# First full version of a hand-synchronised macaron block: eight routed FFN passes and four gated-scan mixers interleaved over 67 slots on five engines

A Trainium2 kernel in raw Bass, reviewed for correctness before it was run.

## The reference

~~~python
import numpy as np
import jax
import jax.numpy as jnp
def _softmax(x, axis=-1):
    return jax.nn.softmax(x, axis=axis)
def _gelu(x):
    return jax.nn.gelu(x, approximate=True)
def _silu(x):
    return jax.nn.silu(x)
def _sigmoid(x):
    return jax.nn.sigmoid(x)
def _layernorm(x, axis=-1, eps=1e-05):
    m = jnp.mean(x, axis=axis, keepdims=True)
    v = jnp.var(x, axis=axis, keepdims=True)
    return (x - m) / jnp.sqrt(v + eps)
def _scatter_add(tgt, idx, src, axis=0):
    return tgt.at[idx].add(src)
def _segment_sum(src, seg, n):
    return jax.ops.segment_sum(src, seg, n)
kernel_name = 'mk_macaron_d1_jaxref_r8_39bb2c'
def setup_inputs(seed: int=0):
    np.random.seed(seed)
    _w = jnp.asarray
    def _L0_attn_setup():
        import jax, jax.numpy as jnp
        import numpy as np
        CHUNK = 32
        ROPE_BASE = 10000.0
        EPS = 1e-06
        def _rmsnorm(x, scale):
            xf = x.astype(jnp.float32)
            rms = jax.lax.rsqrt(jnp.mean(xf * xf, axis=-1, keepdims=True) + EPS)
            out = scale.astype(jnp.float32) * (xf * rms)
            return jnp.clip(out, -60000.0, 60000.0).astype(x.dtype)
        def _rope(v, N, d_head, dtype):
            half = d_head // 2
            inv_freq = 1.0 / ROPE_BASE ** (jnp.arange(0, d_head, 2, dtype=jnp.float32) / d_head)
            freqs = jnp.arange(N, dtype=jnp.float32)[:, None] * inv_freq[None, :]
            cos = jnp.cos(freqs).astype(dtype)[None, :, None, :]
            sin = jnp.sin(freqs).astype(dtype)[None, :, None, :]
            v1, v2 = (v[..., :half], v[..., half:])
            return jnp.concatenate([v1 * cos - v2 * sin, v1 * sin + v2 * cos], axis=-1)
        key = jax.random.key(seed)
        ks = jax.random.split(key, 8)
        B, N, D, H, K = (4, 1024, 128, 16, 4)
        x = jax.random.normal(ks[0], (B, N, D), dtype=jnp.float32)
        norm_scale = jnp.ones((D,), dtype=jnp.float32)
        conv_w = jax.random.normal(ks[1], (D, 1, K), dtype=jnp.float32) * 0.2
        conv_b = jax.random.normal(ks[2], (D,), dtype=jnp.float32) * 0.02
        in_proj_w = jax.random.normal(ks[3], (D, 3 * D), dtype=jnp.float32) * 0.02
        dt_bias = jax.random.normal(ks[4], (D,), dtype=jnp.float32) * 0.5
        head_mix = jnp.eye(H, dtype=jnp.float32) + 0.02 * jax.random.normal(ks[5], (H, H), dtype=jnp.float32)
        out_proj_w = jax.random.normal(ks[6], (D, D), dtype=jnp.float32) * 0.02
        return {'x': x, 'norm_scale': norm_scale, 'conv_w': conv_w, 'conv_b': conv_b, 'in_proj_w': in_proj_w, 'dt_bias': dt_bias, 'head_mix': head_mix, 'out_proj_w': out_proj_w}
    _L0_attn_in = _L0_attn_setup()
    def _L0_ffn_setup():
        import jax, jax.numpy as jnp
        import numpy as np
        B, T, H = (8, 256, 128)
        F = 512
        E = 8
        TOP_K = 2
        key = jax.random.key(seed)
        ks = jax.random.split(key, 6)
        s_h = 1.0 / np.sqrt(H)
        s_f = 1.0 / np.sqrt(F)
        return {'hidden_states': jax.random.normal(ks[0], (B, T, H), dtype=jnp.float32), 'gate_w': jax.random.uniform(ks[1], (H, E), minval=-s_h, maxval=s_h, dtype=jnp.float32), 'w1': jax.random.uniform(ks[2], (E, H, F), minval=-s_h, maxval=s_h, dtype=jnp.float32), 'b1': jax.random.uniform(ks[3], (E, F), minval=-s_h, maxval=s_h, dtype=jnp.float32), 'w2': jax.random.uniform(ks[4], (E, F, H), minval=-s_f, maxval=s_f, dtype=jnp.float32), 'b2': jax.random.uniform(ks[5], (E, H), minval=-s_f, maxval=s_f, dtype=jnp.float32)}
    _L0_ffn_in = _L0_ffn_setup()
    _d = {'L0_attn_x': _L0_attn_in['x'], 'L0_attn_norm_scale': _L0_attn_in['norm_scale'], 'L0_attn_conv_w': _L0_attn_in['conv_w'], 'L0_attn_conv_b': _L0_attn_in['conv_b'], 'L0_attn_in_proj_w': _L0_attn_in['in_proj_w'], 'L0_attn_dt_bias': _L0_attn_in['dt_bias'], 'L0_attn_head_mix': _L0_attn_in['head_mix'], 'L0_attn_out_proj_w': _L0_attn_in['out_proj_w'], 'L0_ffn_gate_w': _L0_ffn_in['gate_w'], 'L0_ffn_w1': _L0_ffn_in['w1'], 'L0_ffn_b1': _L0_ffn_in['b1'], 'L0_ffn_w2': _L0_ffn_in['w2'], 'L0_ffn_b2': _L0_ffn_in['b2']}
    _x0 = _d['L0_attn_x']
    _d['L0_attn_x'] = jax.random.normal(jax.random.fold_in(jax.random.key(seed), 1), (4, 1024, 128), dtype=_x0.dtype)
    del _x0
    return _d
def reference(L0_attn_x, L0_attn_norm_scale, L0_attn_conv_w, L0_attn_conv_b, L0_attn_in_proj_w, L0_attn_dt_bias, L0_attn_head_mix, L0_attn_out_proj_w, L0_ffn_gate_w, L0_ffn_w1, L0_ffn_b1, L0_ffn_w2, L0_ffn_b2):
    def _L0_attn_ref(x, norm_scale, conv_w, conv_b, in_proj_w, dt_bias, head_mix, out_proj_w):
        import jax, jax.numpy as jnp
        import numpy as np
        CHUNK = 32
        ROPE_BASE = 10000.0
        EPS = 1e-06
        def _rmsnorm(x, scale):
            xf = x.astype(jnp.float32)
            rms = jax.lax.rsqrt(jnp.mean(xf * xf, axis=-1, keepdims=True) + EPS)
            out = scale.astype(jnp.float32) * (xf * rms)
            return jnp.clip(out, -60000.0, 60000.0).astype(x.dtype)
        def _rope(v, N, d_head, dtype):
            half = d_head // 2
            inv_freq = 1.0 / ROPE_BASE ** (jnp.arange(0, d_head, 2, dtype=jnp.float32) / d_head)
            freqs = jnp.arange(N, dtype=jnp.float32)[:, None] * inv_freq[None, :]
            cos = jnp.cos(freqs).astype(dtype)[None, :, None, :]
            sin = jnp.sin(freqs).astype(dtype)[None, :, None, :]
            v1, v2 = (v[..., :half], v[..., half:])
            return jnp.concatenate([v1 * cos - v2 * sin, v1 * sin + v2 * cos], axis=-1)
        residual = x
        B, N, D = x.shape
        H = head_mix.shape[0]
        d_head = D // H
        xn = _rmsnorm(x, norm_scale)
        K = conv_w.shape[-1]
        xc = jax.lax.conv_general_dilated(xn.transpose(0, 2, 1), conv_w, window_strides=(1,), padding=[(K - 1, 0)], feature_group_count=D, dimension_numbers=('NCH', 'OIH', 'NCH'))
        xc = (xc + conv_b[None, :, None]).transpose(0, 2, 1)
        xc = xc * jax.nn.sigmoid(xc)
        fused = xc @ in_proj_w
        dt_raw, v, gate_raw = jnp.split(fused, 3, axis=-1)
        dt = jnp.clip(jax.nn.softplus(dt_raw.astype(jnp.float32) + dt_bias.astype(jnp.float32)), 0.001, 2.0).astype(dt_raw.dtype)
        gate = jax.nn.sigmoid(gate_raw)
        log_alpha = -dt.astype(jnp.float32)
        v_rot = _rope(v.reshape(B, N, H, d_head), N, d_head, x.dtype).reshape(B, N, D)
        v_in = (v_rot * dt).astype(jnp.float32)
        pad = -N % CHUNK
        if pad:
            v_in = jnp.pad(v_in, ((0, 0), (0, pad), (0, 0)))
            log_alpha = jnp.pad(log_alpha, ((0, 0), (0, pad), (0, 0)))
        Np = N + pad
        nc = Np // CHUNK
        v_ch = v_in.reshape(B, nc, CHUNK, D)
        la_ch = log_alpha.reshape(B, nc, CHUNK, D)
        L = jnp.clip(jnp.cumsum(la_ch, axis=2), -20.0, 0.0)
        L_max = jnp.max(L, axis=2, keepdims=True)
        L_st = L - L_max
        cum_scaled = jnp.cumsum(jnp.exp(-L_st) * v_ch, axis=2)
        chunk_out = jnp.exp(L_st) * cum_scaled
        if nc > 1:
            bdecay = L[:, :, -1, :]
            bout = chunk_out[:, :, -1, :]
            cum_decay = jnp.clip(jnp.cumsum(bdecay, axis=1), -80.0, 0.0)
            stab = jnp.max(cum_decay, axis=1, keepdims=True)
            ncd = jnp.clip(cum_decay - stab, -20.0, 0.0)
            seeds = bout * jnp.exp(-ncd)
            shifted = jnp.pad(seeds[:, :-1], ((0, 0), (1, 0), (0, 0)))
            carries = jnp.cumsum(shifted, axis=1) * jnp.exp(ncd)
            final = chunk_out + carries[:, :, None, :] * jnp.exp(L)
        else:
            final = chunk_out
        final = final.astype(x.dtype).reshape(B, Np, D)[:, :N, :]
        v_mix = jnp.einsum('bnhd,hm->bnmd', final.reshape(B, N, H, d_head), head_mix)
        final = v_mix.reshape(B, N, D)
        out = final * gate @ out_proj_w
        return residual + out
    def _L0_ffn_ref(hidden_states, gate_w, w1, b1, w2, b2):
        import jax, jax.numpy as jnp
        import numpy as np
        B, T, H = (8, 256, 128)
        F = 512
        E = 8
        TOP_K = 2
        b, t, h = hidden_states.shape
        seq_rep = hidden_states.mean(axis=1)
        router_logits = seq_rep @ gate_w
        probs = jax.nn.softmax(router_logits.astype(jnp.float32), axis=-1)
        top_w, top_i = jax.lax.top_k(probs, TOP_K)
        top_w = top_w / top_w.sum(axis=-1, keepdims=True)
        top_w = top_w.astype(hidden_states.dtype)
        combine = jnp.zeros((b, E), dtype=hidden_states.dtype)
        combine = combine.at[jnp.arange(b)[:, None], top_i].set(top_w)
        out = jnp.zeros_like(hidden_states)
        for e in range(E):
            hmid = jax.nn.gelu(jnp.einsum('bth,hf->btf', hidden_states, w1[e]) + b1[e], approximate=False)
            y = jnp.einsum('btf,fh->bth', hmid, w2[e]) + b2[e]
            out = out + combine[:, e][:, None, None] * y
        return out
    x = L0_attn_x
    x = x + 0.5 * _L0_ffn_ref(_layernorm(x, axis=-1), L0_ffn_gate_w, L0_ffn_w1, L0_ffn_b1, L0_ffn_w2, L0_ffn_b2)
    x = x + _L0_attn_ref(_layernorm(x, axis=-1), L0_attn_norm_scale, L0_attn_conv_w, L0_attn_conv_b, L0_attn_in_proj_w, L0_attn_dt_bias, L0_attn_head_mix, L0_attn_out_proj_w)
    x = x + 0.5 * _L0_ffn_ref(_layernorm(x, axis=-1), L0_ffn_gate_w, L0_ffn_w1, L0_ffn_b1, L0_ffn_w2, L0_ffn_b2)
    return x
_drawn_inputs = setup_inputs
def setup_inputs(seed=0):
    import zlib
    import numpy as np
    out = dict(_drawn_inputs(seed))
    spreads = {'L0_attn_norm_scale': (1.0, 0.6)}
    factors = {'L0_attn_conv_w': 8.0,
     'L0_attn_conv_b': 8.0,
     'L0_attn_in_proj_w': 8.0,
     'L0_attn_dt_bias': 8.0,
     'L0_attn_head_mix': 8.0,
     'L0_attn_out_proj_w': 8.0,
     'L0_ffn_b1': 2.847}
    for name, (base, spread) in spreads.items():
        noise = np.random.default_rng([zlib.crc32(name.encode()), seed]).standard_normal(out[name].shape)
        drawn = base * np.exp(spread * noise) if base else spread * noise
        out[name] = jnp.asarray(drawn.astype(out[name].dtype))
    for name, factor in factors.items():
        out[name] = (out[name] * factor).astype(out[name].dtype)
    return out
~~~

## The kernel

A first version; none has passed the check yet.

The kernel runs the whole layer (half FFN, mixer, half FFN) in one raw Bass program, with x resident in SBUF and explicit semaphores. Each FFN pass covers one batch row: it routes to two experts, loads only those weights, and pipelines up-projection, Gelu and down-projection over eight slots. The preparation of the next pass and the mixer of an earlier row are placed at fixed slot offsets, so that PE, ACT, DVE and Pool fill each other's gaps. The chunked decay recurrence becomes three `tensor_tensor_scan` calls, and sigmoid is written through tanh with the factors of 0.5 folded into the projections.

~~~python
from contextlib import ExitStack
import concourse.bass as bass
from concourse import mybir
ALU = mybir.AluOpType
ACT = mybir.ActivationFunctionType
F32 = mybir.dt.float32
U32 = mybir.dt.uint32
AX_X = mybir.AxisListType.X
P = 128
HALF = 512
CHUNK = 32
LN_EPS, RMS_EPS = 1e-5, 1e-6
XN_MAX = 60000.0
DT_MIN, DT_MAX = 0.001, 2.0
DECAY_MAX, CUM_DECAY_MAX = 20.0, 80.0
LAG = 1
POST = 1
MIX_NORM = 4
MIX_DT, MIX_V, MIX_VS, MIX_GATE = 7, 8, 9, 10
MIX_HEADS = 12
MIX_OUT = 14
PRE_NORM, PRE_ROUTE = 2, 3
def macaron_kernel(nc, x, wpack, gate_w, proj, vecs, rope, out):
    B, N, D = x.shape
    E = gate_w.shape[1]
    F = (wpack.shape[2] - 1) // (2 + 1 / P)
    F = int(round(F))
    FT = F // P
    NT = N // P
    NCH = N // CHUNK
    TOP = 2
    SLOTS = TOP * FT
    PASSES = 2 * B
    PACK = wpack.shape[2]
    W2_AT, B1_AT, B2_AT = F, 2 * F, 2 * F + FT
    HBUF = 4
    assert D == P and N == 2 * HALF and PACK == 2 * F + FT + 1
    H = vecs.shape[1] - 4 - 3
    DH = D // H
    with ExitStack() as ctx:
        def sb(name, shape, dt=F32):
            return ctx.enter_context(nc.sbuf_tensor(name, shape, dt))
        def sem(name):
            return ctx.enter_context(nc.semaphore(name))
        hid_ps = ctx.enter_context(nc.psum_tensor("hid_ps", [P, 2, N], F32))
        y_ps = ctx.enter_context(nc.psum_tensor("y_ps", [P, N], F32))
        aux_ps = ctx.enter_context(nc.psum_tensor("aux_ps", [P, N], F32))
        xt = sb("xt", [P, B, NT, D])
        ident = sb("ident", [P, P])
        ones = sb("ones", [P, P])
        neg_half = sb("neg_half", [P, NT])
        gate_sb = sb("gate_sb", [P, E])
        proj_sb = sb("proj_sb", [P, 5, P])
        vec_sb = sb("vec_sb", [P, 7 + H])
        conv_w, conv_b = vec_sb[:, 0:4], vec_sb[:, 4:5]
        dt_bias, norm_scale, mix_col = vec_sb[:, 5:6], vec_sb[:, 6:7], vec_sb[:, 7:7 + H]
        rope_sb = sb("rope_sb", [P, 2, N])
        head_eye = sb("head_eye", [P, DH])
        mix_sb = sb("mix_sb", [P, H, DH])
        in_chunk = sb("in_chunk", [P, N])
        cum_cap = sb("cum_cap", [P, NCH])
        w_sb = sb("w_sb", [P, 2, TOP, PACK])
        f_stat = sb("f_stat", [P, NT, 6])
        f_mv = sb("f_mv", [P, NT, 2])
        f_ve = sb("f_ve", [P, NT])
        f_rstd = sb("f_rstd", [P, NT])
        f_tok = sb("f_tok", [P, NT, D])
        zt = sb("zt", [P, 2, N])
        zsum = sb("zsum", [P, 1])
        zsum_wide = sb("zsum_wide", [P, P])
        logit = sb("logit", [P, E])
        top_v = sb("top_v", [P, 8])
        top_i = sb("top_i", [P, 8], U32)
        top_d = sb("top_d", [P, 1])
        top_t = sb("top_t", [P, 1])
        coef = sb("coef", [P, 2, TOP])
        bias2a = sb("bias2a", [P, 1])
        bias2 = sb("bias2", [P, 2, 1])
        hid = sb("hid", [P, HBUF, N])
        yt = sb("yt", [P, N])
        m_stat = sb("m_stat", [P, NT, 6])
        m_mv = sb("m_mv", [P, NT, 2])
        m_ve = sb("m_ve", [P, NT])
        m_rstd = sb("m_rstd", [P, NT])
        m_sq = sb("m_sq", [P, NT])
        m_ms = sb("m_ms", [P, NT])
        m_rms = sb("m_rms", [P, NT])
        m_h = sb("m_h", [P, NT, D])
        m_tok = sb("m_tok", [P, NT, D])
        PAD = 3
        xs = sb("xs", [P, PAD + N])
        xc = sb("xc", [P, N])
        xc_tanh = sb("xc_tanh", [P, N])
        silu = sb("silu", [P, N])
        dt_e = sb("dt_e", [P, N])
        dt_raw = sb("dt_raw", [P, N])
        dt_t = sb("dt_t", [P, N])
        decay = sb("decay", [P, N])
        dstep = sb("dstep", [P, N])
        alpha = sb("alpha", [P, N])
        small = sb("small", [P, 2, NCH])
        small_e = sb("small_e", [P, 2, NCH])
        cumd = sb("cumd", [P, NCH])
        ncd = sb("ncd", [P, NCH])
        carry = sb("carry", [P, NCH])
        carry_p = sb("carry_p", [P, NCH])
        va = sb("va", [P, N])
        vb = sb("vb", [P, N])
        vr = sb("vr", [P, N])
        u = sb("u", [P, N])
        local = sb("local", [P, N])
        final = sb("final", [P, N])
        gate_t = sb("gate_t", [P, N])
        gated = sb("gated", [P, N])
        def first_of(t):
            return t[:, :].rearrange("p (c t) -> p c t", t=CHUNK)[:, :, 0]
        def last_of(t):
            return t[:, :].rearrange("p (c t) -> p c t", t=CHUNK)[:, :, CHUNK - 1]
        x_in = [sem(f"x_in{b}") for b in range(B)]
        proj_in, rope_in, small_in = sem("proj_in"), sem("rope_in"), sem("small_in")
        w_in = [sem(f"w_in{i}") for i in range(2)]
        out_done = sem("out_done")
        made_ident, made_const, made_proj, made_mix = (
            sem("made_ident"), sem("made_const"), sem("made_proj"), sem("made_mix"))
        f_stats_step, f_aggr_done = sem("f_stats_step"), sem("f_aggr_done")
        f_var_eps, f_rstd_done, f_norm_done = sem("f_var_eps"), sem("f_rstd_done"), sem("f_norm_done")
        f_turned, zt_ready, zsum_ready, zwide_ready = (
            sem("f_turned"), sem("zt_ready"), sem("zsum_ready"), sem("zwide_ready"))
        logits_up, logits_read, top_ready = sem("logits_up"), sem("logits_read"), sem("top_ready")
        index_ready, diff_ready, tanh_ready, coef_ready = (
            sem("index_ready"), sem("diff_ready"), sem("tanh_ready"), sem("coef_ready"))
        bias2a_ready, bias2_ready, w2_scaled = sem("bias2a_ready"), sem("bias2_ready"), sem("w2_scaled")
        hid_up, hid_ready, hid_used = sem("hid_up"), sem("hid_ready"), sem("hid_used")
        yt_ready, y_turned, x_updated = sem("yt_ready"), sem("y_turned"), sem("x_updated")
        m_stats_step, m_aggr_done, m_pool_step = sem("m_stats_step"), sem("m_aggr_done"), sem("m_pool_step")
        m_h_done, m_norm_done, x_plus_h = sem("m_h_done"), sem("m_norm_done"), sem("x_plus_h")
        m_turned, xs_ready, xs_clipped, conv_step = (
            sem("m_turned"), sem("xs_ready"), sem("xs_clipped"), sem("conv_step"))
        silu_tanh, silu_done = sem("silu_tanh"), sem("silu_done")
        dt_up, dt_exp, dt_ln, dt_done = sem("dt_up"), sem("dt_exp"), sem("dt_ln"), sem("dt_done")
        decay_sum, decay_done, dstep_done, first_done = (
            sem("decay_sum"), sem("decay_done"), sem("dstep_done"), sem("first_done"))
        cumd_done, ncd_done, small_done = sem("cumd_done"), sem("ncd_done"), sem("small_done")
        alpha_exp, small_exp, alpha_done = sem("alpha_exp"), sem("small_exp"), sem("alpha_done")
        v_up, v_cos, vs_up, v_sin, v_rot, u_ready = (
            sem("v_up"), sem("v_cos"), sem("vs_up"), sem("v_sin"), sem("v_rot"), sem("u_ready"))
        local_done, carry_done, carry_scaled, u_seeded, final_done = (
            sem("local_done"), sem("carry_done"), sem("carry_scaled"), sem("u_seeded"), sem("final_done"))
        gate_up, gate_tanh, heads_up, gated_done, out_up, x_mixed = (
            sem("gate_up"), sem("gate_tanh"), sem("heads_up"), sem("gated_done"), sem("out_up"), sem("x_mixed"))
        LAST = PASSES * SLOTS + LAG + POST + 1
        def after_pass(slot, offset):
            q, r = divmod(slot - offset, SLOTS)
            return [q - 1] if r == 0 and 1 <= q <= PASSES else []
        def mixer_at(slot, offset):
            return [b for b in after_pass(slot, offset) if b < B]
        def before_pass(slot, offset):
            q, r = divmod(slot - offset, SLOTS)
            return [q + 1] if r == 0 and 0 <= q < PASSES - 1 else []
        block = ctx.enter_context(nc.Block())
        @block.sync
        def _(sp):
            def load_x(b):
                sp.dma_start(xt[:, b, :, :], x[b].rearrange("(t p) d -> p t d", p=P)).then_inc(x_in[b], 16)
            def load_experts(q):
                if q >= 2:
                    sp.wait_ge(hid_used, SLOTS * (q - 1))
                    sp.wait_ge(bias2_ready, q - 1)
                sp.wait_ge(index_ready, q + 1)
                for k in range(TOP):
                    e = sp.value_load(top_i[0:1, k:k + 1], min_val=0, max_val=E - 1)
                    src = wpack[bass.ds(e, 1), :, :].rearrange("e p n -> p (e n)")
                    sp.dma_start(w_sb[:, q % 2, k, :], src).then_inc(w_in[q % 2], 16)
            load_x(0)
            sp.dma_start(gate_sb[:, :], gate_w).then_inc(small_in, 16)
            sp.dma_start(vec_sb[:, :], vecs).then_inc(small_in, 16)
            load_x(1)
            load_experts(0)
            load_x(2)
            load_x(3)
            for slot in range(LAST):
                for q in after_pass(slot, POST + 1):
                    if q >= B:
                        sp.wait_ge(x_updated, q + 1)
                        sp.dma_start(out[q - B].rearrange("(t p) d -> p t d", p=P),
                                     xt[:, q - B, :, :]).then_inc(out_done, 16)
                for q in before_pass(slot, PRE_ROUTE):
                    load_experts(q)
            sp.wait_ge(out_done, 16 * B)
        @block.gpsimd
        def _(pool):
            pool.dma_start(proj_sb[:, :, :], proj.rearrange("p (k n) -> p k n", n=P)).then_inc(proj_in, 16)
            pool.dma_start(rope_sb[:, :, :], rope.rearrange("k p n -> p k n")).then_inc(rope_in, 16)
            nc.gpsimd.memset(ident[:, :], 0.0).then_inc(made_ident, 1)
            pool.wait_ge(made_ident, 1)
            nc.gpsimd.affine_select(out=ident[:, :], in_=ident[:, :], compare_op=ALU.not_equal, fill=1.0,
                                    base=0, pattern=[[-1, P]], channel_multiplier=1).then_inc(made_ident, 1)
            nc.gpsimd.memset(neg_half[:, :], -0.5).then_inc(made_const, 1)
            nc.gpsimd.memset(ones[:, :], 1.0).then_inc(made_const, 1)
            nc.gpsimd.memset(xs[:, 0:PAD], 0.0).then_inc(made_const, 1)
            nc.gpsimd.memset(dstep[:, 0:1], 0.0).then_inc(made_const, 1)
            nc.gpsimd.memset(small[:, 1, 0:1], 0.0).then_inc(made_const, 1)
            nc.gpsimd.memset(cum_cap[:, :], CUM_DECAY_MAX).then_inc(made_const, 1)
            def pass_rstd(q):
                pool.wait_ge(f_aggr_done, NT * (q + 1))
                if q:
                    pool.wait_ge(f_norm_done, NT * q)
                nc.gpsimd.tensor_scalar(f_ve[:, :], f_mv[:, :, 1], LN_EPS, None, ALU.add).then_inc(f_var_eps, 1)
                pool.wait_ge(f_var_eps, q + 1)
                nc.gpsimd.tensor_tensor(f_rstd[:, :], f_ve[:, :], neg_half[:, :], ALU.pow).then_inc(f_rstd_done, 1)
            def scale_w2(q):
                pool.wait_ge(w_in[q % 2], 16 * TOP * (q // 2 + 1))
                pool.wait_ge(coef_ready, TOP * (q + 1))
                for k in range(TOP):
                    w2 = w_sb[:, q % 2, k, W2_AT:W2_AT + F]
                    nc.gpsimd.tensor_scalar(w2, w2, coef[:, q % 2, k:k + 1], None, ALU.mult).then_inc(w2_scaled, 1)
            STEPS = 6
            def mixer_rms(b):
                n = STEPS * b
                pool.wait_ge(m_aggr_done, NT * (b + 1))
                if b:
                    pool.wait_ge(m_norm_done, NT * b)
                nc.gpsimd.tensor_scalar(m_ve[:, :], m_mv[:, :, 1], LN_EPS, None, ALU.add).then_inc(m_pool_step, 1)
                pool.wait_ge(m_pool_step, n + 1)
                nc.gpsimd.tensor_tensor(m_rstd[:, :], m_ve[:, :], neg_half[:, :], ALU.pow).then_inc(m_pool_step, 1)
                pool.wait_ge(m_pool_step, n + 2)
                nc.gpsimd.tensor_tensor(m_sq[:, :], m_rstd[:, :], m_rstd[:, :], ALU.mult).then_inc(m_pool_step, 1)
                pool.wait_ge(m_pool_step, n + 3)
                nc.gpsimd.tensor_tensor(m_ms[:, :], m_sq[:, :], m_mv[:, :, 1], ALU.mult).then_inc(m_pool_step, 1)
                pool.wait_ge(m_pool_step, n + 4)
                nc.gpsimd.tensor_scalar(m_ms[:, :], m_ms[:, :], RMS_EPS, None, ALU.add).then_inc(m_pool_step, 1)
                pool.wait_ge(m_pool_step, n + 5)
                nc.gpsimd.tensor_tensor(m_rms[:, :], m_ms[:, :], neg_half[:, :], ALU.pow).then_inc(m_pool_step, 1)
            def mixer_residual(b):
                pool.wait_ge(m_h_done, NT * (b + 1))
                xb = xt[:, b, :, :]
                nc.gpsimd.tensor_tensor(xb, xb, m_h[:, :, :], ALU.add).then_inc(x_plus_h, 1)
            def mixer_input(b):
                pool.wait_ge(v_cos, b + 1)
                pool.wait_ge(v_sin, b + 1)
                if b:
                    pool.wait_ge(final_done, b)
                nc.gpsimd.tensor_tensor(vr[:, :], va[:, :], vb[:, :], ALU.add).then_inc(v_rot, 1)
                pool.wait_ge(v_rot, b + 1)
                pool.wait_ge(dt_done, b + 1)
                nc.gpsimd.tensor_tensor(u[:, :], vr[:, :], dt_t[:, :], ALU.mult).then_inc(u_ready, 1)
            pool.wait_ge(made_const, 2)
            pass_rstd(0)
            nc.gpsimd.memset(in_chunk[:, :], 1.0).then_inc(made_const, 1)
            pool.wait_ge(made_const, 7)
            nc.gpsimd.memset(first_of(in_chunk), 0.0).then_inc(made_const, 1)
            scale_w2(0)
            for slot in range(LAST):
                for q in before_pass(slot, PRE_NORM):
                    pass_rstd(q)
                for b in mixer_at(slot, POST + 1):
                    mixer_rms(b)
                    mixer_residual(b)
                for q in before_pass(slot, PRE_ROUTE + 2):
                    scale_w2(q)
                for b in mixer_at(slot, MIX_VS):
                    mixer_input(b)
        @block.scalar
        def _(act):
            def turn_z(q):
                act.wait_ge(f_turned, q + 1)
                if q >= 2:
                    act.wait_ge(hid_up, SLOTS * (q - 1))
                if q:
                    act.wait_ge(zwide_ready, q)
                nc.scalar.activation(zt[:, q % 2, :], aux_ps[:, :], ACT.Copy,
                                     accum_out=zsum[:, :]).then_inc(zt_ready, 1)
            def top_tanh(q):
                act.wait_ge(diff_ready, q + 1)
                nc.scalar.activation(top_t[:, :], top_d[:, :], ACT.Tanh, scale=0.5 / N).then_inc(tanh_ready, 1)
            def gelu(slot):
                q, t = divmod(slot, SLOTS)
                act.wait_ge(hid_up, slot + 1)
                if slot >= HBUF:
                    act.wait_ge(hid_used, slot - HBUF + 1)
                if t == 0:
                    act.wait_ge(w_in[q % 2], 16 * TOP * (q // 2 + 1))
                k, f = divmod(t, FT)
                bias = w_sb[:, q % 2, k, B1_AT + f:B1_AT + f + 1]
                nc.scalar.activation(hid[:, slot % HBUF, :], hid_ps[:, slot % 2, :], ACT.Gelu,
                                     bias=bias).then_inc(hid_ready, 1)
            def pass_out(q):
                act.wait_ge(hid_used, SLOTS * (q + 1))
                act.wait_ge(bias2_ready, q + 1)
                if q:
                    act.wait_ge(y_turned, q)
                nc.scalar.activation(yt[:, :], y_ps[:, :], ACT.Identity,
                                     bias=bias2[:, q % 2, :]).then_inc(yt_ready, 1)
            def mixer_scale(b):
                act.wait_ge(m_turned, b + 1)
                if b:
                    act.wait_ge(conv_step, 4 * b)
                nc.scalar.activation(xs[:, PAD:], aux_ps[:, :], ACT.Copy, scale=norm_scale).then_inc(xs_ready, 1)
            def mixer_silu(b):
                act.wait_ge(conv_step, 4 * (b + 1))
                if b:
                    act.wait_ge(silu_done, b)
                nc.scalar.activation(xc_tanh[:, :], xc[:, :], ACT.Tanh, scale=0.5).then_inc(silu_tanh, 1)
            def mixer_dt(b):
                act.wait_ge(dt_up, b + 1)
                if b:
                    act.wait_ge(dt_done, b)
                nc.scalar.preload_act_table_set("natural_log_exp_and_others")
                nc.scalar.activation(dt_e[:, :], aux_ps[:, :], ACT.Exp, bias=dt_bias).then_inc(dt_exp, 1)
                act.wait_ge(dt_exp, b + 1)
                nc.scalar.activation(dt_raw[:, :], dt_e[:, :], ACT.Ln, bias=1.0).then_inc(dt_ln, 1)
            def mixer_decay(b):
                act.wait_ge(dstep_done, b + 1)
                if b:
                    act.wait_ge(final_done, b)
                nc.scalar.preload_act_table_set("natural_log_exp_and_others")
                nc.scalar.activation(alpha[:, :], dstep[:, :], ACT.Exp).then_inc(alpha_exp, 1)
                act.wait_ge(small_done, b + 1)
                nc.scalar.activation(small_e[:, :, :], small[:, :, :], ACT.Exp).then_inc(small_exp, 1)
            def mixer_gate(b):
                act.wait_ge(gate_up, b + 1)
                if b:
                    act.wait_ge(gated_done, b)
                nc.scalar.activation(gate_t[:, :], aux_ps[:, :], ACT.Tanh, scale=0.5).then_inc(gate_tanh, 1)
            act.wait_ge(small_in, 32)
            act.wait_ge(made_const, 6)
            turn_z(0)
            top_tanh(0)
            for slot in range(LAST):
                for b in mixer_at(slot, MIX_DT):
                    mixer_silu(b)
                if slot < PASSES * SLOTS:
                    gelu(slot)
                for q in after_pass(slot, POST - 1):
                    pass_out(q)
                for q in before_pass(slot, PRE_NORM):
                    turn_z(q)
                for q in before_pass(slot, PRE_ROUTE):
                    top_tanh(q)
                for b in mixer_at(slot, MIX_NORM):
                    mixer_scale(b)
                for b in mixer_at(slot, MIX_DT):
                    mixer_dt(b)
                for b in mixer_at(slot, MIX_V + 1):
                    mixer_decay(b)
                for b in mixer_at(slot, MIX_GATE):
                    mixer_gate(b)
        @block.tensor
        def _(pe):
            def up(slot):
                q, t = divmod(slot, SLOTS)
                k, f = divmod(t, FT)
                if t == 0:
                    pe.wait_ge(w_in[q % 2], 16 * TOP * (q // 2 + 1))
                    pe.wait_ge(zt_ready, q + 1)
                if slot >= 2:
                    pe.wait_ge(hid_ready, slot - 1)
                w1 = w_sb[:, q % 2, k, f * P:(f + 1) * P]
                for h in range(2):
                    cols = slice(h * HALF, (h + 1) * HALF)
                    last = nc.tensor.matmul(hid_ps[:, slot % 2, cols], w1, zt[:, q % 2, cols],
                                            start=True, stop=True)
                last.then_inc(hid_up, 1)
            def down(slot):
                q, t = divmod(slot, SLOTS)
                k, f = divmod(t, FT)
                pe.wait_ge(hid_ready, slot + 1)
                if t == 0:
                    pe.wait_ge(w2_scaled, TOP * (q + 1))
                    if q:
                        pe.wait_ge(yt_ready, q)
                w2 = w_sb[:, q % 2, k, W2_AT + f * P:W2_AT + (f + 1) * P]
                for h in range(2):
                    cols = slice(h * HALF, (h + 1) * HALF)
                    last = nc.tensor.matmul(y_ps[:, cols], w2, hid[:, slot % HBUF, cols],
                                            start=t == 0, stop=t == SLOTS - 1)
                last.then_inc(hid_used, 1)
            reader = []
            def take_aux(*next_reader):
                if reader:
                    pe.wait_ge(*reader.pop())
                reader.append(next_reader)
            def turn(tiles):
                for t in range(NT):
                    last = nc.tensor.transpose(aux_ps[:, t * P:(t + 1) * P], tiles(t), ident[:, :])
                return last
            def project(w, src):
                for h in range(2):
                    cols = slice(h * HALF, (h + 1) * HALF)
                    last = nc.tensor.matmul(aux_ps[:, cols], w, src[:, cols], start=True, stop=True)
                return last
            def pre_norm(q):
                pe.wait_ge(f_norm_done, NT * (q + 1))
                take_aux(zt_ready, q + 1)
                turn(lambda t: f_tok[:, t, :]).then_inc(f_turned, 1)
            def pre_route(q):
                pe.wait_ge(zwide_ready, q + 1)
                take_aux(logits_read, q + 1)
                nc.tensor.matmul(aux_ps[:, 0:E], zsum_wide[:, :], gate_sb[:, :],
                                 start=True, stop=True).then_inc(logits_up, 1)
            def post(q):
                pe.wait_ge(yt_ready, q + 1)
                take_aux(x_updated, q + 1)
                turn(lambda t: yt[:, t * P:(t + 1) * P]).then_inc(y_turned, 1)
            def mixer_norm(b):
                pe.wait_ge(m_norm_done, NT * (b + 1))
                take_aux(xs_ready, b + 1)
                turn(lambda t: m_tok[:, t, :]).then_inc(m_turned, 1)
            def mixer_dt(b):
                pe.wait_ge(silu_done, b + 1)
                take_aux(dt_exp, b + 1)
                project(proj_sb[:, 0, :], silu).then_inc(dt_up, 1)
            def mixer_v(b):
                take_aux(v_cos, b + 1)
                project(proj_sb[:, 1, :], silu).then_inc(v_up, 1)
            def mixer_vs(b):
                take_aux(v_sin, b + 1)
                project(proj_sb[:, 2, :], silu).then_inc(vs_up, 1)
            def mixer_gate(b):
                take_aux(gate_tanh, b + 1)
                project(proj_sb[:, 3, :], silu).then_inc(gate_up, 1)
            def mixer_heads(b):
                pe.wait_ge(final_done, b + 1)
                take_aux(gated_done, b + 1)
                project(mix_sb[:, :, :].rearrange("p m d -> p (m d)"), final).then_inc(heads_up, 1)
            def mixer_out(b):
                pe.wait_ge(gated_done, b + 1)
                take_aux(x_mixed, b + 1)
                for t in range(NT):
                    cols = slice(t * P, (t + 1) * P)
                    last = nc.tensor.matmul(aux_ps[:, cols], gated[:, cols], proj_sb[:, 4, :],
                                            start=True, stop=True)
                last.then_inc(out_up, 1)
            pe.wait_ge(made_ident, 2)
            pre_norm(0)
            pe.wait_ge(small_in, 32)
            pre_route(0)
            pe.wait_ge(made_proj, 1)
            pe.wait_ge(made_mix, H)
            for slot in range(LAST):
                if slot < PASSES * SLOTS:
                    up(slot)
                if LAG <= slot < PASSES * SLOTS + LAG:
                    down(slot - LAG)
                for q in after_pass(slot, POST):
                    post(q)
                for q in before_pass(slot, PRE_NORM):
                    pre_norm(q)
                for q in before_pass(slot, PRE_ROUTE):
                    pre_route(q)
                for b in mixer_at(slot, MIX_NORM):
                    mixer_norm(b)
                for b in mixer_at(slot, MIX_DT):
                    mixer_dt(b)
                for b in mixer_at(slot, MIX_V):
                    mixer_v(b)
                for b in mixer_at(slot, MIX_VS):
                    mixer_vs(b)
                for b in mixer_at(slot, MIX_GATE):
                    mixer_gate(b)
                for b in mixer_at(slot, MIX_HEADS):
                    mixer_heads(b)
                for b in mixer_at(slot, MIX_OUT):
                    mixer_out(b)
        @block.vector
        def _(dve):
            V = nc.vector
            def pass_stats(q):
                b = q % B
                if q < B:
                    dve.wait_ge(x_in[b], 16)
                else:
                    dve.wait_ge(x_mixed, b + 1)
                if q:
                    dve.wait_ge(f_rstd_done, q)
                for t in range(NT):
                    V.bn_stats(f_stat[:, t, :], xt[:, b, t, :]).then_inc(f_stats_step, 1)
                for t in range(NT):
                    dve.wait_ge(f_stats_step, NT * q + t + 1)
                    V.bn_aggr(f_mv[:, t, :], f_stat[:, t, :]).then_inc(f_aggr_done, 1)
            def pass_normalise(q):
                dve.wait_ge(f_rstd_done, q + 1)
                if q:
                    dve.wait_ge(f_turned, q)
                dve.wait_ge(f_aggr_done, NT * (q + 1))
                for t in range(NT):
                    V.tensor_scalar(f_tok[:, t, :], xt[:, q % B, t, :], f_mv[:, t, 0:1], f_rstd[:, t:t + 1],
                                    ALU.subtract, ALU.mult).then_inc(f_norm_done, 1)
            def widen_sum(q):
                dve.wait_ge(zt_ready, q + 1)
                if q:
                    dve.wait_ge(logits_up, q)
                V.tensor_scalar(zsum_wide[:, :], ones[:, :], zsum[:, 0:1], None, ALU.mult).then_inc(zwide_ready, 1)
            def route(q):
                dve.wait_ge(logits_up, q + 1)
                V.tensor_copy(logit[:, :], aux_ps[:, 0:E]).then_inc(logits_read, 1)
                dve.wait_ge(logits_read, q + 1)
                V.max(top_v[:, :], logit[:, :]).then_inc(top_ready, 1)
                dve.wait_ge(top_ready, q + 1)
                if q:
                    dve.wait_ge(w_in[(q - 1) % 2], 16 * TOP * ((q - 1) // 2 + 1))
                V.max_index(top_i[:, :], top_v[:, :], logit[:, :]).then_inc(index_ready, 1)
                if q:
                    dve.wait_ge(tanh_ready, q)
                V.tensor_tensor(top_d[:, :], top_v[:, 0:1], top_v[:, 1:2], ALU.subtract).then_inc(diff_ready, 1)
            def coefficients(q):
                dve.wait_ge(tanh_ready, q + 1)
                for k in range(TOP):
                    V.tensor_scalar(coef[:, q % 2, k:k + 1], top_t[:, :], 0.25 if k == 0 else -0.25, 0.25,
                                    ALU.mult, ALU.add).then_inc(coef_ready, 1)
            def out_bias(q):
                dve.wait_ge(w_in[q % 2], 16 * TOP * (q // 2 + 1))
                dve.wait_ge(coef_ready, TOP * (q + 1))
                b2 = [w_sb[:, q % 2, k, B2_AT:B2_AT + 1] for k in range(TOP)]
                V.tensor_scalar(bias2a[:, :], b2[0], coef[:, q % 2, 0:1], None, ALU.mult).then_inc(bias2a_ready, 1)
                dve.wait_ge(bias2a_ready, q + 1)
                V.scalar_tensor_tensor(bias2[:, q % 2, :], b2[1], coef[:, q % 2, 1:2], bias2a[:, :],
                                       ALU.mult, ALU.add).then_inc(bias2_ready, 1)
            def update_x(q):
                dve.wait_ge(y_turned, q + 1)
                xb = xt[:, q % B, :, :].rearrange("p t d -> p (t d)")
                V.tensor_tensor(xb, aux_ps[:, :], xb, ALU.add).then_inc(x_updated, 1)
            def mixer_stats(b):
                dve.wait_ge(x_updated, b + 1)
                for t in range(NT):
                    V.bn_stats(m_stat[:, t, :], xt[:, b, t, :]).then_inc(m_stats_step, 1)
                if b:
                    dve.wait_ge(m_pool_step, 6 * b)
                for t in range(NT):
                    dve.wait_ge(m_stats_step, NT * b + t + 1)
                    V.bn_aggr(m_mv[:, t, :], m_stat[:, t, :]).then_inc(m_aggr_done, 1)
            def mixer_normalise(b):
                dve.wait_ge(m_pool_step, 6 * b + 2)
                dve.wait_ge(m_aggr_done, NT * (b + 1))
                if b:
                    dve.wait_ge(x_plus_h, b)
                for t in range(NT):
                    V.tensor_scalar(m_h[:, t, :], xt[:, b, t, :], m_mv[:, t, 0:1], m_rstd[:, t:t + 1],
                                    ALU.subtract, ALU.mult).then_inc(m_h_done, 1)
                dve.wait_ge(m_pool_step, 6 * (b + 1))
                if b:
                    dve.wait_ge(m_turned, b)
                for t in range(NT):
                    dve.wait_ge(m_h_done, NT * b + t + 1)
                    V.tensor_scalar(m_tok[:, t, :], m_h[:, t, :], m_rms[:, t:t + 1], None,
                                    ALU.mult).then_inc(m_norm_done, 1)
            def mixer_conv(b):
                dve.wait_ge(xs_ready, b + 1)
                V.tensor_scalar(xs[:, PAD:], xs[:, PAD:], XN_MAX, -XN_MAX, ALU.min, ALU.max).then_inc(xs_clipped, 1)
                dve.wait_ge(xs_clipped, b + 1)
                V.tensor_scalar(xc[:, :], xs[:, 0:N], conv_w[:, 0:1], conv_b, ALU.mult, ALU.add).then_inc(conv_step, 1)
                for k in range(1, 4):
                    dve.wait_ge(conv_step, 4 * b + k)
                    V.scalar_tensor_tensor(xc[:, :], xs[:, k:k + N], conv_w[:, k:k + 1], xc[:, :],
                                           ALU.mult, ALU.add).then_inc(conv_step, 1)
            def mixer_silu(b):
                dve.wait_ge(silu_tanh, b + 1)
                if b:
                    dve.wait_ge(gate_up, b)
                V.scalar_tensor_tensor(silu[:, :], xc_tanh[:, :], 1.0, xc[:, :],
                                       ALU.add, ALU.mult).then_inc(silu_done, 1)
            def mixer_decay(b):
                dve.wait_ge(dt_ln, b + 1)
                if b:
                    dve.wait_ge(u_ready, b)
                V.tensor_scalar(dt_t[:, :], dt_raw[:, :], DT_MIN, DT_MAX, ALU.max, ALU.min).then_inc(dt_done, 1)
                dve.wait_ge(dt_done, b + 1)
                V.tensor_tensor_scan(decay[:, :], in_chunk[:, :], dt_t[:, :], 0.0,
                                     ALU.mult, ALU.add).then_inc(decay_sum, 1)
                dve.wait_ge(decay_sum, b + 1)
                V.tensor_scalar(decay[:, :], decay[:, :], DECAY_MAX, None, ALU.min).then_inc(decay_done, 1)
                dve.wait_ge(decay_done, b + 1)
                if b:
                    dve.wait_ge(alpha_exp, b)
                V.tensor_tensor(dstep[:, 1:N], decay[:, 0:N - 1], decay[:, 1:N], ALU.subtract).then_inc(dstep_done, 1)
                if b:
                    dve.wait_ge(small_exp, b)
                V.tensor_scalar(small[:, 0, :], first_of(decay), -1.0, None, ALU.mult).then_inc(first_done, 1)
                V.tensor_tensor_scan(cumd[:, :], last_of(decay), cum_cap[:, :], 0.0,
                                     ALU.add, ALU.min).then_inc(cumd_done, 1)
                dve.wait_ge(cumd_done, b + 1)
                V.tensor_scalar(ncd[:, :], cumd[:, :], cumd[:, 0:1], DECAY_MAX,
                                ALU.subtract, ALU.min).then_inc(ncd_done, 1)
                dve.wait_ge(ncd_done, b + 1)
                V.tensor_tensor(small[:, 1, 1:NCH], ncd[:, 0:NCH - 1], ncd[:, 1:NCH],
                                ALU.subtract).then_inc(small_done, 1)
            def mixer_cos(b):
                dve.wait_ge(v_up, b + 1)
                if b:
                    dve.wait_ge(v_rot, b)
                V.tensor_tensor(va[:, :], aux_ps[:, :], rope_sb[:, 0, :], ALU.mult).then_inc(v_cos, 1)
            def mixer_sin(b):
                dve.wait_ge(vs_up, b + 1)
                V.tensor_tensor(vb[:, :], aux_ps[:, :], rope_sb[:, 1, :], ALU.mult).then_inc(v_sin, 1)
            def mixer_scan(b):
                dve.wait_ge(alpha_exp, b + 1)
                V.memset(first_of(alpha), 0.0).then_inc(alpha_done, 1)
                dve.wait_ge(alpha_done, b + 1)
                dve.wait_ge(u_ready, b + 1)
                V.tensor_tensor_scan(local[:, :], alpha[:, :], u[:, :], 0.0, ALU.mult, ALU.add).then_inc(local_done, 1)
                dve.wait_ge(local_done, b + 1)
                dve.wait_ge(small_exp, b + 1)
                V.tensor_tensor_scan(carry[:, 1:NCH], last_of(local)[:, 0:NCH - 1], small_e[:, 1, 1:NCH], 0.0,
                                     ALU.add, ALU.mult).then_inc(carry_done, 1)
                dve.wait_ge(carry_done, b + 1)
                V.tensor_tensor(carry_p[:, 1:NCH], carry[:, 1:NCH], small_e[:, 0, 1:NCH],
                                ALU.mult).then_inc(carry_scaled, 1)
                dve.wait_ge(carry_scaled, b + 1)
                V.tensor_tensor(first_of(u)[:, 1:NCH], first_of(u)[:, 1:NCH], carry_p[:, 1:NCH],
                                ALU.add).then_inc(u_seeded, 1)
                dve.wait_ge(u_seeded, b + 1)
                if b:
                    dve.wait_ge(heads_up, b)
                V.tensor_tensor_scan(final[:, :], alpha[:, :], u[:, :], 0.0, ALU.mult, ALU.add).then_inc(final_done, 1)
            def mixer_gated(b):
                dve.wait_ge(gate_tanh, b + 1)
                dve.wait_ge(heads_up, b + 1)
                if b:
                    dve.wait_ge(out_up, b)
                V.scalar_tensor_tensor(gated[:, :], gate_t[:, :], 1.0, aux_ps[:, :],
                                       ALU.add, ALU.mult).then_inc(gated_done, 1)
            def mixer_add(b):
                dve.wait_ge(out_up, b + 1)
                dve.wait_ge(x_plus_h, b + 1)
                xb = xt[:, b, :, :].rearrange("p t d -> p (t d)")
                V.tensor_tensor(xb, aux_ps[:, :], xb, ALU.add).then_inc(x_mixed, 1)
            pass_stats(0)
            pass_normalise(0)
            dve.wait_ge(made_const, 2)
            widen_sum(0)
            route(0)
            coefficients(0)
            dve.wait_ge(proj_in, 16)
            flat = proj_sb[:, :, :].rearrange("p k n -> p (k n)")
            V.tensor_scalar(flat, flat, 0.5, None, ALU.mult).then_inc(made_proj, 1)
            dve.wait_ge(made_ident, 2)
            dve.wait_ge(small_in, 32)
            V.tensor_reduce(head_eye[:, :], ident[:, :].rearrange("p (h d) -> p d h", d=DH), AX_X,
                            ALU.add).then_inc(made_proj, 1)
            dve.wait_ge(made_proj, 2)
            for m in range(H):
                V.tensor_scalar(mix_sb[:, m, :], head_eye[:, :], mix_col[:, m:m + 1], None,
                                ALU.mult).then_inc(made_mix, 1)
            out_bias(0)
            dve.wait_ge(made_const, 8)
            dve.wait_ge(rope_in, 16)
            for slot in range(LAST):
                for q in before_pass(slot, PRE_NORM - 1):
                    pass_stats(q)
                    pass_normalise(q)
                for q in after_pass(slot, POST):
                    update_x(q)
                for b in mixer_at(slot, POST):
                    mixer_stats(b)
                    mixer_normalise(b)
                for q in before_pass(slot, PRE_NORM):
                    widen_sum(q)
                for q in before_pass(slot, PRE_ROUTE):
                    route(q)
                    coefficients(q)
                for b in mixer_at(slot, MIX_NORM):
                    mixer_conv(b)
                for b in mixer_at(slot, MIX_DT):
                    mixer_silu(b)
                for q in before_pass(slot, PRE_ROUTE + 2):
                    out_bias(q)
                for b in mixer_at(slot, MIX_DT + 1):
                    mixer_decay(b)
                for b in mixer_at(slot, MIX_V):
                    mixer_cos(b)
                for b in mixer_at(slot, MIX_VS):
                    mixer_sin(b)
                for b in mixer_at(slot, MIX_HEADS - 1):
                    mixer_scan(b)
                for b in mixer_at(slot, MIX_HEADS):
                    mixer_gated(b)
                for b in mixer_at(slot, MIX_OUT):
                    mixer_add(b)
def kernel(L0_attn_x, L0_attn_norm_scale, L0_attn_conv_w, L0_attn_conv_b, L0_attn_in_proj_w, L0_attn_dt_bias,
           L0_attn_head_mix, L0_attn_out_proj_w, L0_ffn_gate_w, L0_ffn_w1, L0_ffn_b1, L0_ffn_w2, L0_ffn_b2):
    import numpy as np
    import concourse.bacc as bacc
    from concourse.bass_utils import run_bass_kernel_spmd
    def arr(a):
        return np.ascontiguousarray(np.asarray(a))
    x = arr(L0_attn_x)
    B, N, D = x.shape
    H = L0_attn_head_mix.shape[0]
    dh = D // H
    E, _, F = L0_ffn_w1.shape
    ft = F // D
    w2 = arr(L0_ffn_w2).reshape(E, ft, D, D).transpose(0, 2, 1, 3).reshape(E, D, F)
    b1 = arr(L0_ffn_b1).reshape(E, ft, D).transpose(0, 2, 1)
    b2 = arr(L0_ffn_b2)[:, :, None]
    wpack = np.concatenate([arr(L0_ffn_w1), w2, b1, b2], axis=2)
    win = arr(L0_attn_in_proj_w)
    swapped = win[:, D:2 * D].reshape(D, H, 2, dh // 2)[:, :, ::-1, :].reshape(D, D)
    proj = np.concatenate([win[:, :2 * D], swapped, win[:, 2 * D:], arr(L0_attn_out_proj_w)], axis=1)
    vecs = np.concatenate([arr(L0_attn_conv_w).reshape(D, -1), arr(L0_attn_conv_b)[:, None],
                           arr(L0_attn_dt_bias)[:, None], arr(L0_attn_norm_scale)[:, None],
                           np.repeat(arr(L0_attn_head_mix), dh, axis=0)], axis=1)
    inv = (1.0 / np.float32(10000.0) ** (np.arange(0, dh, 2, dtype=np.float32) / np.float32(dh))).astype(np.float32)
    ang = (np.arange(N, dtype=np.float32)[None, :] * inv[:, None]).astype(np.float32).astype(np.float64)
    cos, sin = np.cos(ang), np.sin(ang)
    rope = np.stack([np.tile(np.concatenate([cos, cos]), (H, 1)),
                     np.tile(np.concatenate([-sin, sin]), (H, 1))]).astype(np.float32)
    ins = {"x_dram": x, "wpack_dram": wpack, "gate_w_dram": arr(L0_ffn_gate_w), "proj_dram": proj,
           "vecs_dram": vecs, "rope_dram": rope}
    from concourse import mybir as mb
    nc = bacc.Bacc("TRN2", target_bir_lowering=False, num_devices=1)
    aps = []
    for name in list(ins):
        a = ins[name] = np.ascontiguousarray(ins[name])
        aps.append(nc.dram_tensor(name, a.shape, mb.dt.from_np(a.dtype), kind="ExternalInput").ap())
    res = nc.dram_tensor("out_dram", x.shape, mb.dt.float32, kind="ExternalOutput").ap()
    macaron_kernel(nc, *aps, res)
    r = run_bass_kernel_spmd(nc, [ins], core_ids=[0])
    return r.results[0]["out_dram"]
~~~

## The check

The check is the build for the chip, then a run in the instruction-level simulator with its race detector on. The run must end, and the outputs must be finite and agree with the reference within bounds. The ways it can end:

A. it passes
B. a data race: two accesses to the same memory (SBUF, PSUM or DRAM) that nothing orders, a PSUM bank conflict among them
C. a semaphore race: a wait that different increments can meet, or an increment or clear that is not ordered with a wait and can change what the wait sees
D. deadlock or hang: instructions wait on each other for ever, whether the build finds the cycle, the simulator stops, or the run times out
E. NaN or inf turns up in an output or on the way
F. wrong values: finite, but they differ from the reference by more than the check allows
G. a read of memory that was never written or still holds another tile's data, or an access out of bounds
H. the build refuses the kernel: no space, an operand or instruction that the hardware rules do not allow, or a check of the builder such as low-precision accumulation
I. the chip stops the program with an error

## The review, before the run

**Cross-engine order (highest risk).** Each engine runs its own in-order stream. The slot loops must therefore place a producer ahead of anything on its engine that waits for the consumer. With SLOTS = 8, `before_pass(slot, o)` fires for pass p at 8(p-1)+o, and `mixer_at(slot, o)` fires for row b at 8(b+1)+o.

Slot 9 closes. DVE runs `pass_stats(2)` and `pass_normalise(2)`, which needs `f_rstd_done` ≥ 3 from Pool slot 10. Pool's last earlier work is `scale_w2(1)` at slot 5. `mixer_normalise(0)` then needs `mixer_rms(0)`, also at Pool slot 10, whose inputs are already produced.

Slot 17 does not close:
- DVE first takes `before_pass(slot, PRE_NORM - 1)`, which is pass 3. `pass_normalise(3)` blocks on `dve.wait_ge(f_rstd_done, q + 1)`, value 4.
- The fourth increment comes from Pool's `pass_rstd(3)`, under `before_pass(slot, PRE_NORM)`, at slot 18.
- Before that, Pool slot 17 runs `mixer_at(slot, MIX_VS)`, which is `mixer_input(0)`. It blocks on `pool.wait_ge(v_sin, b + 1)`, value 1.
- `v_sin` is raised only by DVE's `mixer_sin(0)`, later in DVE slot 17, behind `pass_normalise(3)`.

DVE waits for Pool and Pool waits for DVE. PE gives no way out: `mixer_vs(0)` follows `post(1)` in aux_ps, and its `take_aux` waits for `x_updated` ≥ 2. DVE's `update_x(1)` raises that, and it too sits behind `pass_normalise(3)`. Nothing depends on timing. Slot 17 is the first coincidence because `mixer_input` first appears there. This is the place that deserves the least trust.

**Could something fail earlier?**
- aux_ps: every writer goes through `take_aux`, which waits for the previous reader. Each reader waits on its own `*_up` or `*_turned` semaphore. Safe.
- hid_ps: `up(slot)` waits `hid_ready` ≥ slot-1, so Gelu of slot-2 has read that half. Safe.
- hid: four buffers, with `hid_used` ≥ slot-3. Safe.
- y_ps: the first `down` of a pass waits `yt_ready` ≥ q, and `pass_out` waits `hid_used` ≥ 8(q+1). Safe.
- w_sb: a reload waits `hid_used` ≥ 8(q-1) and `bias2_ready` ≥ q-1. Two DMAs give 32 per visit, and all waits are on full multiples. Safe.
- top_i: `max_index` waits for the previous expert load, which follows the `value_load`. Safe.
- zt, zsum, zsum_wide, coef, bias2 and f_mv are ordered directly or through a chain. The first mixer's same-engine read-after-write steps carry waits.
- made_const: eight Pool increments in order; the waits at 2, 6, 7 and 8 match.

**Space.** PSUM uses 4+2+2 banks, all eight. The Trainium skill's page "PSUM — Partial Sum Buffer" limits one matmul output to a 2 KiB bank, and the 512-column halves obey it. SBUF is about 165 KB per partition. There are roughly 82 semaphores. All fit.

**Uninitialised reads.** The xs pad, dstep column 0 and small[:,1,0] are cleared by Pool before ACT passes `made_const` ≥ 6. carry column 0 is never read.

**Numerics.** RMS comes from var·rstd², which is right for a layernormed row. Capping the scan equals clipping the cumulative sum, because the steps are positive. Seeding the first element of each chunk reproduces carries·exp(L). exp at a chunk boundary reaches at most e^20 and is then overwritten. The rope swap, the head-mix matrix and the 0.5 factors check out. The simulated hang would come before any comparison.

**Builder risk.** Pool `ALU.pow` in `tensor_tensor`, `preload_act_table_set`, and `bias=1.0` on Ln depend on library support not visible here. This is the main alternative.

Chances: A 2%, B 4%, C 2%, D 83%, E 1%, F 1%, G 1%, H 5%, I 1%.

Forecast: D.

## The result

The version deadlocked.

~~~text
DeadlockException: Deadlock detected!
simulate(): machine quiescent with 30 timeline(s) still parked — deadlock:
  core 0 I-1038: parked on DeviceAcquire { device: Engine { engine: PE, component: WAIT_STAGE }, role: OTHER, parts: DeviceParts { mask: 65535, mode: 0 } }
  core 0 I-1038: parked on SemWait { wait: SyncWait { sync_type: semaphore, id: 138, ant_name: Some("x_updated"), wait_mode: sem_ge_imm, wait_value: Some(2), wait_reg: None }, receive_overhead_ns: 29 }
  core 0 I-1039: parked on DeviceAcquire { device: Engine { engine: PE, component: WAIT_STAGE }, role: OTHER, parts: DeviceParts { mask: 65535, mode: 0 } }
  core 0 I-1041: parked on DeviceAcquire { device: Engine { engine: PE, component: WAIT_STAGE }, role: OTHER, parts: DeviceParts { mask: 65535, mode: 0 } }
  core 0 I-1042: parked on DeviceAcquire { device: Engine { engine: PE, component: WAIT_STAGE }, role: OTHER, parts: DeviceParts { mask: 65535, mode: 0 } }
  core 0 I-1044: parked on DeviceAcquire { device: Engine { engine: PE, component: WAIT_STAGE }, role: OTHER, parts: DeviceParts { mask: 65535, mode: 0 } }
  core 0 I-1045: parked on DeviceAcquire { device: Engine { engine: PE, component: WAIT_STAGE }, role: OTHER, parts: DeviceParts { mask: 65535, mode: 0 } }
  core 0 I-1047: parked on DeviceAcquire { device: Engine { engine: PE, component: WAIT_STAGE }, role: OTHER, parts: DeviceParts { mask: 65535, mode: 0 } }
  core 0 I-151: parked on SemWait { wait: SyncWait { sync_type: semaphore, id: 126, ant_name: Some("index_ready"), wait_mode: sem_ge_imm, wait_value: Some(4), wait_reg: None }, receive_overhead_ns: 0 }
  core 0 I-1895: parked on SemWait { wait: SyncWait { sync_type: semaphore, id: 117, ant_name: Some("f_rstd_done"), wait_mode: sem_ge_imm, wait_value: Some(4), wait_reg: None }, receive_overhead_ns: 11 }
  core 0 I-372: parked on SemWait { wait: SyncWait { sync_type: semaphore, id: 168, ant_name: Some("v_sin"), wait_mode: sem_ge_imm, wait_value: Some(1), wait_reg: None }, receive_overhead_ns: 35 }
  core 0 I-374: parked on DeviceAcquire { device: Engine { engine: Pool, component: WAIT_STAGE }, role: OTHER, parts: DeviceParts { mask: 65535, mode: 0 } }
  core 0 I-581: parked on SemWait { wait: SyncWait { sync_type: semaphore, id: 133, ant_name: Some("hid_up"), wait_mode: sem_ge_imm, wait_value: Some(19), wait_reg: None }, receive_overhead_ns: 4 }
  Core 0: DVE waits for PL, PL waits for DVE.
[cut]
~~~

## The repair

A later version passed the same check. Against the failing version:

~~~diff
--- before.py
+++ after.py
@@ -251,10 +251,11 @@
             nc.gpsimd.memset(first_of(in_chunk), 0.0).then_inc(made_const, 1)
             scale_w2(0)
             for slot in range(LAST):
-                for q in before_pass(slot, PRE_NORM):
+                for q in before_pass(slot, PRE_NORM - 1):
                     pass_rstd(q)
+                for b in mixer_at(slot, POST):
+                    mixer_rms(b)
                 for b in mixer_at(slot, POST + 1):
-                    mixer_rms(b)
                     mixer_residual(b)
                 for q in before_pass(slot, PRE_ROUTE + 2):
                     scale_w2(q)
@@ -647,11 +648,13 @@
             for slot in range(LAST):
                 for q in before_pass(slot, PRE_NORM - 1):
                     pass_stats(q)
-                    pass_normalise(q)
                 for q in after_pass(slot, POST):
                     update_x(q)
                 for b in mixer_at(slot, POST):
                     mixer_stats(b)
+                for q in before_pass(slot, PRE_NORM):
+                    pass_normalise(q)
+                for b in mixer_at(slot, POST + 1):
                     mixer_normalise(b)
                 for q in before_pass(slot, PRE_NORM):
                     widen_sum(q)
~~~

## Which parts matter

Each of these was run through the same check:

- only the part of the repair at lines 254 to 257 (from `for q in before_pass(slot, PRE_NORM):`) of the failing version: passed the check
- only the part of the repair at lines 650 to 650 (from `pass_normalise(q)`) of the failing version: deadlocked, as before
- only the part of the repair at lines 655 to 655 (from `mixer_normalise(b)`) of the failing version: failed with a data race ("RaceCondition: Single-core race (core 0) / WRITE(f_tok) without proper synchronization with prior op WRITE(f_tok) which is DVE instruction #68, but this WRITE is only synchronized with DVE instructions through #67. / Prior Instruction I-1700 : DVE TensorScalarPtr wait:S[f_aggr_done]>=16 out=[dt.float32@f_tok_set:[[1024, 128], [1, 128]]] in=[dt.float32@xt_set+1024:[[4096, 128], [1, 128]], dt.float32@f_mv_set:[[16, 128], [1, 1]], dt.float32@f_rstd_set:[[8, 128], [1, 1]]] op0=AluOpType.subtract reverse0=False op1=AluOpType.mult reverse1=False apply_transpos")

## Why

**Fault.** Two helper calls sit in an order on DVE and on Pool that no single order of events can satisfy. SLOTS is 8, so `before_pass(slot, o)` gives pass p at slot 8(p-1)+o, and `mixer_at(slot, o)` gives row b at slot 8(b+1)+o. At slot 17 the two schedules meet.

Code order first:
- DVE, slot 17: `pass_stats(3)`, `pass_normalise(3)`, `update_x(1)`, `mixer_stats(1)`, `mixer_normalise(1)`, and later `mixer_sin(0)`.
- Pool, slot 17: `mixer_input(0)`. Pool, slot 18: `pass_rstd(3)`, then `mixer_rms(1)`.
- PE, slot 17: `up(17)`, `down(16)`, `post(1)`, then `mixer_vs(0)`.

DVE parks in `pass_normalise(3)` on `f_rstd_done` ≥ 4. The fourth increment is in `pass_rstd(3)`, which Pool holds behind `mixer_input(0)`. Pool parks there on `v_sin` ≥ 1, which only `mixer_sin(0)` raises, and DVE holds that behind `pass_normalise(3)`.

**The message.** It shows DVE's and Pool's waits and states "DVE waits for PL, PL waits for DVE." `pass_stats(4)` also waits for `f_rstd_done` at 4, but PE's wait for `x_updated` at 2 shows that `update_x(1)` has not run, so DVE is still in `pass_normalise(3)`.

The other engines are held up by this cycle:
- PE's wait is the `take_aux` in `mixer_vs(0)`, after `post(1)`.
- ACT waits for `hid_up` at 19, which is `gelu(18)`, because PE stopped after `up(17)`.
- SP waits for `index_ready` at 4, in `load_experts(3)`.

**Repair.** The Pool part alone, lines 254 to 257, passed the check. It moves two calls:
- `pass_rstd` goes to `PRE_NORM - 1`, so `pass_rstd(3)` comes at Pool slot 17 ahead of `mixer_input(0)`. Its inputs come from `pass_stats(3)` and `pass_normalise(2)`, both ahead of DVE's wait.
- `mixer_rms` goes to `POST`, so `mixer_rms(1)` also precedes `mixer_input(0)`. In the failing order a second cycle stood behind the first. DVE's `mixer_normalise(1)` waits for `m_pool_step` ≥ 8, ahead of `mixer_sin(0)`, while `mixer_rms(1)` was at Pool slot 18 behind `mixer_input(0)`.

By the code, both moves are needed when DVE is left as it is; neither was run alone. No wait is removed or lowered, so this is a cure and not a silenced check.

**The DVE part is not needed.** Its two pieces fail when run apart:
- Line 650 alone deletes the slot loop's only call of `pass_normalise`. `f_norm_done` then stays at 8, and PE's `pre_norm(1)` would wait for 16. The run says only that it deadlocked; its parked list is not shown.
- Line 655 alone adds a second call while the first remains, so `pass_normalise(1)` writes `f_tok` twice with waits that are already met. That is the reported write-write race. The prior instruction's `f_aggr_done` ≥ 16 fits q = 1.

**Not settled.** The two DVE pieces together, with Pool unchanged, were not run. By the code, DVE would then reach `mixer_sin(0)` in slot 17 before the waits on `f_rstd_done` ≥ 4 and `m_pool_step` ≥ 8, so slot 17 should pass. The later slots are not shown for that variant.

## On a chip

Yes. The engines run their own instruction streams and DVE and Pool would each wait for a semaphore that only the other can raise, so the kernel would hang until the execution timeout. This rests on the code's order and on the Trainium skill's "Debugging Trainium Hangs", which lists an unsatisfiable set of semaphore waits as a cause of hangs; no chip run is shown.

## The review in hindsight

The review was right, and the deciding step was to lay out slot 17 on DVE and Pool separately. It set `pass_normalise(3)` ahead of `mixer_sin(0)` on one engine and `mixer_input(0)` ahead of `pass_rstd(3)` on the other. The wait values it gave (`f_rstd_done` 4, `v_sin` 1, `x_updated` 2) are the ones in the tool's message.

One real gap: it stopped at the first cycle. The same slot holds a second one, in which `mixer_normalise(1)` waits for `m_pool_step` ≥ 8 while `mixer_rms(1)` sits at Pool slot 18, also behind `mixer_input(0)`. The review checked this pair only at slot 9, for row 0, when no `mixer_input` is in the stream. A reader who moved only `pass_rstd` on the review's word would, by the code, hang again at slot 17 (not run).

## What to carry to other kernels

When in-order engine streams are built from helpers at slot offsets, write out each engine's call order slot by slot, through a full period in which every helper has come into play (each helper fires at its own slot, so no single slot holds them all), and check that no wait stands ahead of the increment that its producer depends on. A slot from the ramp-up, such as slot 9 here, can close although the steady state does not. After finding one cycle, follow the rest of the same slot, since another pair may be held behind the same call. When moving a call, delete the old place and add the new one together: here the deletion alone deadlocked and the addition alone raced.
